# Causal depthwise convolution and GRU scan, each with a residual addition

A Trainium2 kernel in raw Bass, and a series of changes to it. Each change is traced through the code, then its result is given.

The kernel keeps the 512 features as 128 partitions by 4 columns and walks 256 time steps in one unrolled loop per engine. `x1`, the input plus its 16-tap convolution, lives in a 144-step ring: VectorE builds most of it tap by tap from the two `xb` windows, and PE matmuls build parts of the first 48 steps. PE adds input products and recurrent products into six PSUM banks `pg`, which ScalarE seeds with the biases; VectorE transposes them out and runs the gates as two scans per half, ScalarE applies sigmoid and tanh, and GpSimd forms z·h and adds h into `x1` for the store. Nothing orders the engines except explicit semaphores, counted per step, per half and per tap.

## The reference

~~~python
import numpy as np
import jax
import jax.numpy as jnp
def _softmax(x, axis=-1):
    return jax.nn.softmax(x, axis=axis)
def _gelu(x):
    return jax.nn.gelu(x, approximate=True)
def _silu(x):
    return jax.nn.silu(x)
def _sigmoid(x):
    return jax.nn.sigmoid(x)
def _layernorm(x, axis=-1, eps=1e-05):
    m = jnp.mean(x, axis=axis, keepdims=True)
    v = jnp.var(x, axis=axis, keepdims=True)
    return (x - m) / jnp.sqrt(v + eps)
def _scatter_add(tgt, idx, src, axis=0):
    return tgt.at[idx].add(src)
def _segment_sum(src, seg, n):
    return jax.ops.segment_sum(src, seg, n)
kernel_name = 'mk_cond_resid_d2_seqx_r4_ea204d'
def setup_inputs(seed: int=0):
    np.random.seed(seed)
    _w = jnp.asarray
    def _rec_inputs():
        import jax
        import jax.numpy as jnp
        _rk = jax.random.key(seed)
        x = -0.000125 + 0.9999 * jax.random.normal(jax.random.fold_in(_rk, 1), (16, 256, 512), jnp.float32)
        _lenS = 256 - jax.random.randint(jax.random.fold_in(_rk, 7), (16,), 0, max(1, 256 // 4) + 1, jnp.int32)
        _lenS2 = 256 - jax.random.randint(jax.random.fold_in(_rk, 8), (16,), 0, max(1, 256 // 4) + 1, jnp.int32)
        cond_2048 = 0.000782532 + 0.100527 * jax.random.normal(jax.random.fold_in(_rk, 11), (16, 512), jnp.float32)
        return (x, cond_2048)
    x, cond_2048 = _rec_inputs()
    def _L0_cond_setup():
        import jax, jax.numpy as jnp
        import numpy as np
        key = jax.random.key(seed)
        k1, k2 = jax.random.split(key)
        B, T, C, K = (4, 1024, 512, 4)
        x = jax.random.normal(k1, (B, T, C), dtype=jnp.float32)
        w = jax.random.normal(k2, (K, 1, C), dtype=jnp.float32) * 0.1
        return {'x': x, 'w': w}
    _L0_cond_all = _L0_cond_setup()
    _L0_cond_in = {k: v for k, v in _L0_cond_all.items() if k in ()}
    del _L0_cond_all
    def _L1_cond_setup():
        import jax, jax.numpy as jnp
        import numpy as np
        B, T, D = (16, 128, 512)
        key = jax.random.key(seed)
        k0, k1, k2, k3 = jax.random.split(key, 4)
        scale = 1.0 / np.sqrt(D)
        return {'initial_state': jax.random.normal(k0, (B, D), jnp.float32), 'inputs': jax.random.normal(k1, (B, T, D), jnp.float32), 'W_ih': jax.random.normal(k2, (D, 3 * D), jnp.float32) * scale, 'W_hh': jax.random.normal(k3, (D, 3 * D), jnp.float32) * scale, 'b_ih': jnp.zeros((3 * D,), jnp.float32), 'b_hh': jnp.zeros((3 * D,), jnp.float32)}
    _L1_cond_all = _L1_cond_setup()
    _L1_cond_in = {k: v for k, v in _L1_cond_all.items() if k in ('W_ih', 'W_hh', 'b_ih', 'b_hh')}
    del _L1_cond_all
    return {'x': x, 'cond_2048': cond_2048, 'L1_cond_W_ih': _L1_cond_in['W_ih'], 'L1_cond_W_hh': _L1_cond_in['W_hh'], 'L1_cond_b_ih': _L1_cond_in['b_ih'], 'L1_cond_b_hh': _L1_cond_in['b_hh']}
def reference(x, cond_2048, L1_cond_W_ih, L1_cond_W_hh, L1_cond_b_ih, L1_cond_b_hh):
    import jax
    import jax.numpy as jnp
    def _L0_cond_ref(x, w):
        import jax, jax.numpy as jnp
        import numpy as np
        K = w.shape[0]
        C = x.shape[-1]
        y = jax.lax.conv_general_dilated(x, w, window_strides=(1,), padding=[(K - 1, 0)], dimension_numbers=('NHC', 'HIO', 'NHC'), feature_group_count=C)
        return y
    def _L1_cond_ref(initial_state, inputs, W_ih, W_hh, b_ih, b_hh):
        import jax, jax.numpy as jnp
        import numpy as np
        B, T, D = (16, 128, 512)
        def cell(h, x):
            gi = x @ W_ih + b_ih
            gh = h @ W_hh + b_hh
            i_r, i_z, i_n = jnp.split(gi, 3, axis=-1)
            h_r, h_z, h_n = jnp.split(gh, 3, axis=-1)
            r = jax.nn.sigmoid(i_r + h_r)
            z = jax.nn.sigmoid(i_z + h_z)
            n = jnp.tanh(i_n + r * h_n)
            h_new = (1.0 - z) * n + z * h
            return (h_new, h_new)
        xs = jnp.swapaxes(inputs, 0, 1)
        _, hs = jax.lax.scan(cell, initial_state, xs)
        return jnp.swapaxes(hs, 0, 1)
    x = x + _L0_cond_ref(x, cond_2048[:, None, :])
    x = x + _L1_cond_ref(cond_2048, x, L1_cond_W_ih, L1_cond_W_hh, L1_cond_b_ih, L1_cond_b_hh)
    return x
_drawn_inputs = setup_inputs
def setup_inputs(seed=0):
    import zlib
    import numpy as np
    out = dict(_drawn_inputs(seed))
    spreads = {'L1_cond_b_ih': (0.0, 0.1), 'L1_cond_b_hh': (0.0, 0.1)}
    factors = {}
    for name, (base, spread) in spreads.items():
        noise = np.random.default_rng([zlib.crc32(name.encode()), seed]).standard_normal(out[name].shape)
        drawn = base * np.exp(spread * noise) if base else spread * noise
        out[name] = jnp.asarray(drawn.astype(out[name].dtype))
    for name, factor in factors.items():
        out[name] = (out[name] * factor).astype(out[name].dtype)
    return out
~~~

## The kernel

This version passes the check below.

~~~python
import concourse.bass as bass
from concourse import mybir
from contextlib import ExitStack
F32 = mybir.dt.float32
BF16 = mybir.dt.bfloat16
ALU = mybir.AluOpType
ACT = mybir.ActivationFunctionType
P = 128
J, C, D = 4, 4, 32
B, T, F = 16, 256, 512
K = 16
CB = C * B
H = 2
CH = C // H
HB = CH * B
G = 2 * CH
TB = 16
NB = T // TB
BANDED = range(1, C)
NQ = P // G
W2 = 2 * TB
LONG = [(a, min(a + W2, T)) for a in range(W2 + TB, T, W2)]
KEEP = 144
LAP = K - 1 + W2
QT = 4
NT = TB // QT
TAPS = 3 * K
FEW = 4
WARM = 6
LATE = 22
IDLE = {0: 5, 1: 3}
M2 = T // 2
RZ, IN, END = CH * D, 3 * CH * D, 4 * CH * D
Q = 3
THIN = 245
STORES = [(n * TB, (n + 1) * TB) for n in range(NB - 1)] + [(T - 16, T - 8), (T - 8, T - 2), (T - 2, T - 1)]
def build(nc, x, cond, w_ih, w_hh, b_ih, b_hh, out):
    assert J * D == P
    ctx = ExitStack()
    with ctx:
        def sb(name, shape, dt=F32):
            return ctx.enter_context(nc.sbuf_tensor(name, shape, dt))
        def pb(name, n=512):
            return ctx.enter_context(nc.psum_tensor(name, [P, n], F32))
        def sem(name):
            return ctx.enter_context(nc.semaphore(name))
        def halves(name):
            return [sem(f"{name}{f}") for f in range(H)]
        x1 = sb("x1", [P, C, KEEP * B])
        xs = sb("xs", [P, C, TB * B])
        xw = {c: sb(f"xw{c}", [P, NQ, 2, B]) for c in BANDED}
        tz = {c: sb(f"tz{c}", [P, NQ, G * K]) for c in BANDED}
        xb = [sb(f"xb{k}", [P, C, LAP * B]) for k in range(2)]
        cpad = sb("cpad", [P, C, TAPS])
        eye = sb("eye", [P, P])
        wih = sb("wih", [P, C, 3 * C, P])
        whh = sb("whh", [P, C, 4 * F])
        cnd = sb("cnd", [P, C, B])
        bih = sb("bih", [P, 3 * C])
        bhh = sb("bhh", [P, 3 * C])
        bcol = sb("bcol", [P, H, 4, CH])
        bc = sb("bc", [P, H, END])
        pre = sb("pre", [P, B])
        zeros = sb("zeros", [P, 512], BF16)
        gt = sb("gt", [P, H, G, D])
        gn = sb("gn", [P, 2, 2, H, CH, B, 2])
        rz = sb("rz", [P, H, 2, HB, 2])
        an = sb("an", [P, H, HB, 2])
        zcp = sb("zcp", [P, H, 2 * CH, B, 2])
        nzh = sb("nzh", [P, H, 2 * CH, B, 2])
        hp = sb("hp", [P, 2, 2 * C + 1, B, 2])
        pg = [[pb(f"pg{q}{f}") for f in range(H)] for q in range(Q)]
        pcv = [pb(f"pcv{q}") for q in range(2)]
        scratch = nc.dram_tensor("taps", (P, C, TAPS), F32)
        s_cnd = sem("s_cnd")
        s_small = sem("s_small")
        s_xs = sem("s_xs")
        s_wih = [sem(f"s_wih{c}") for c in range(C)]
        s_whh = [sem(f"s_whh{c}") for c in range(C)]
        s_whn = sem("s_whn")
        s_xw = {c: sem(f"s_xw{c}") for c in BANDED}
        s_xe = sem("s_xe")
        s_early = sem("s_early")
        s_xb = [[sem(f"s_xb{k}{c}") for c in range(C)] for k in range(len(LONG))]
        s_scr = sem("s_scr")
        s_tz = {c: sem(f"s_tz{c}") for c in BANDED}
        s_out = [sem(f"s_out{k}") for k in range(len(STORES))]
        s_zero = sem("s_zero")
        s_clear = sem("s_clear")
        s_cp = sem("s_cp")
        s_band = sem("s_band")
        s_bits = sem("s_bits")
        s_bcol = sem("s_bcol")
        s_bc = sem("s_bc")
        s_first = sem("s_first")
        s_eye = sem("s_eye")
        s_dg = sem("s_dg")
        s_c3 = sem("s_c3")
        s_ev = sem("s_ev")
        s_long = sem("s_long")
        s_cv = sem("s_cv")
        s_x1 = sem("s_x1")
        s_seed = halves("s_seed")
        s_gi = halves("s_gi")
        s_tin = halves("s_tin")
        s_gh = halves("s_gh")
        s_trz = halves("s_trz")
        s_tn = halves("s_tn")
        s_rz = halves("s_rz")
        s_zc = halves("s_zc")
        s_zh = halves("s_zh")
        s_an = halves("s_an")
        s_n = halves("s_n")
        s_h = halves("s_h")
        s_o = sem("s_o")
        s_last = sem("s_last")
        s_fin = halves("s_fin")
        block = ctx.enter_context(nc.Block())
        def h_of(t, c):
            return hp[:, (t + 1) % 2, 1:, :, 1].rearrange("p (c u) b -> p u c b", u=2)[:, 0, c]
        def diagonal(lag):
            return xb[0][:, :, :].rearrange("p c n -> p (c n)")[:, lag * P:(lag + 1) * P]
        def chunks(a):
            return a.rearrange("p (c b) -> p c b", b=B)
        def x1_of(c, a, b):
            return x1[:, c, a % KEEP * B:(a % KEEP + b - a) * B]
        def window(k):
            return xb[k % 2]
        def products(t):
            def until(t):
                n = C * (t + 1) if t <= THIN else C * (THIN + 1) + (C - 1) * (t - THIN)
                return 2 * H * C + min(n, H * C * (M2 - 2))
            return range(until(t - 1), until(t))
        def inputs(t):
            return range(t + 2, min(t + 3, T))
        def share(total, steps, t):
            a, b = steps
            return range(total * min(max(t - a, 0), b - a) // (b - a), total * min(max(t + 1 - a, 0), b - a) // (b - a))
        ROUNDS = {1: 4, 2: 6, 3: 9}
        TURNED = {1: (5, 7), 2: (7, 9), 3: (10, 12)}
        EARLY = (1, 12)
        SPANS = [(a - W2 - 4, a - 4) for a, _ in LONG]
        BAND = {1: 0, 2: 2, 3: 4}
        WINDOWS = {1: (1, 3), 2: (3, 5), 3: (5, 7)}
        PIECES = 4
        FIRST = [(lag, c) for lag in range(FEW) for c in range(C - 1)]
        REST = [(lag, c) for lag in range(K) for c in range(C - 1)]
        TAPPED = [(pair, lag) for pair in range(C // 2) for lag in range(K)]
        LEFT, WHOLE, RIGHT = 0, 1, 2
        LONGS = 3 * len(TAPPED)
        def arriving(k, c):
            at = SPANS[k][0] + K * (c // 2) - 3 * (c % 2)
            return (at - 3, at - 1) if k == c == 0 else (at - 6, at - 2)
        @block.sync
        def _(sp):
            def band(c, g):
                if c == BANDED[0] and g == 0:
                    sp.wait_ge(s_scr, 16)
                    sp.wait_ge(s_band, len(BANDED))
                sp.dma_start(tz[c][W2 * g:W2 * (g + 1), :, g * K:(g + 1) * K],
                             bass.AP(scratch, (g * C + c) * TAPS, [[1, W2], [G * C * TAPS, NQ], [1, K]])
                             ).then_inc(s_tz[c], 16)
            def load(c, q):
                i, g = divmod(q, G)
                sp.dma_start(xw[c][W2 * g:W2 * (g + 1), :, i, :],
                             x[:, c, TB * i * B:(TB * i + W2) * B].rearrange("(p e) (w b) -> e w p b", e=G, b=B)[g]
                             ).then_inc(s_xw[c], 16)
            def load_long(k, c, i):
                a, b = LONG[k]
                if i == c == k == 0:
                    sp.wait_ge(s_c3, 1)
                if i == c == 0 and k == 1:
                    sp.wait_ge(s_early, K)
                if i == 0 and k >= 2:
                    sp.wait_ge(s_long, LONGS * (k - 2) + 3 * K * (c // 2 + 1))
                n = (K - 1 + b - a) * B
                at, to = n * i // PIECES, n * (i + 1) // PIECES
                first = (a - K + 1) * B
                sp.dma_start(window(k)[:, c, at:to], x[:, c, first + at:first + to]).then_inc(s_xb[k][c], 16)
            def store(k, c):
                a, b = STORES[k]
                sp.wait_ge(s_o, b)
                sp.dma_start(out[:, c, a * B:b * B], x1_of(c, a, b)).then_inc(s_out[k], 16)
            sp.dma_start(cnd[:, :, :], cond).then_inc(s_cnd, 16)
            sp.dma_start(xs[:, :, :], x[:, :, 0:TB * B]).then_inc(s_xs, 16)
            for c in range(C):
                sp.dma_start(wih[:, c, :, :], w_ih[:, c, :, :]).then_inc(s_wih[c], 16)
            for c in range(C):
                sp.dma_start(whh[:, c, F:], w_hh[:, c, :]).then_inc(s_whh[c], 16)
            sp.wait_ge(s_whh[C - 2], 16)
            sp.dma_start(xb[1][:, 0, :], x[:, 0, B:(W2 + TB) * B]).then_inc(s_xe, 16)
            for t in range(T):
                sp.wait_ge(s_h[0], t + 1)
                for c in BANDED:
                    if t == BAND[c]:
                        for g in range(G):
                            band(c, g)
                    for q in share(2 * G, WINDOWS[c], t):
                        load(c, q)
                for k in range(len(LONG)):
                    for c in range(C):
                        for i in share(PIECES, arriving(k, c), t):
                            load_long(k, c, i)
                for k, (a, b) in enumerate(STORES[:NB - 1]):
                    for c in share(C, (b, b + C), t):
                        store(k, c)
                for k, (a, b) in enumerate(STORES[NB - 1:-1], NB - 1):
                    if b == t:
                        sp.wait_ge(s_o, b)
                        sp.dma_start(out[:, :, a * B:b * B], x1_of(slice(None), a, b)).then_inc(s_out[k], 16)
            a, b = STORES[-1]
            sp.wait_ge(s_o, b)
            sp.dma_start(out[:, :, a * B:b * B], x1_of(slice(None), a, b)).then_inc(s_out[len(STORES) - 1], 16)
            sp.wait_ge(s_o, T)
            sp.dma_start(out[:, 0:CH, (T - 1) * B:], x1_of(slice(0, CH), T - 1, T)).then_inc(s_fin[0], 16)
            sp.wait_ge(s_last, 1)
            sp.dma_start(out[:, CH:, (T - 1) * B:], x1_of(slice(CH, C), T - 1, T)).then_inc(s_fin[1], 16)
            for k in range(len(STORES)):
                sp.wait_ge(s_out[k], 16 * (C if k < NB - 1 else 1))
            for f in range(H):
                sp.wait_ge(s_fin[f], 16)
        @block.gpsimd
        def _(pool):
            pool.memset(cpad[:, :, :], 0.0).then_inc(s_cp, 1)
            pool.memset(eye[:, :], 1.0).then_inc(s_eye, 1)
            pool.wait_ge(s_eye, 1)
            pool.affine_select(eye[:, :], eye[:, :], [[-1, P]], ALU.is_equal, 0.0, base=0,
                               channel_multiplier=1).then_inc(s_eye, 1)
            pool.wait_ge(s_cnd, 16)
            pool.wait_ge(s_cp, 1)
            pool.tensor_copy(cpad[:, :, K:2 * K], cnd[:, :, :]).then_inc(s_cp, 1)
            pool.wait_ge(s_cp, 2)
            pool.tensor_scalar(cpad[:, :, 2 * K - 1:2 * K], cpad[:, :, 2 * K - 1:2 * K], 1.0, None,
                               ALU.add).then_inc(s_cp, 1)
            pool.memset(an[:, :, :, :], 0.0).then_inc(s_zero, 1)
            pool.memset(rz[:, :, :, :, :], 0.0).then_inc(s_zero, 1)
            pool.memset(zcp[:, :, :, :, :], 0.0).then_inc(s_zero, 1)
            pool.memset(nzh[:, :, :, :, :], 0.0).then_inc(s_zero, 1)
            pool.wait_ge(s_bc, H)
            for c in BANDED:
                pool.memset(tz[c][:, :, :], 0.0).then_inc(s_band, 1)
            def add_out(t):
                for f in range(H):
                    pool.wait_ge(s_h[f], t + 2)
                o = x1_of(slice(None), t, t + 1)
                pool.tensor_tensor(o, o, h_of(t, slice(None)), ALU.add).then_inc(s_o, 1)
            for t in range(T):
                for f in range(H):
                    pool.wait_ge(s_rz[f], t + 1)
                    pool.wait_ge(s_h[f], t + 1)
                    pool.tensor_tensor(nzh[:, f, ::2, :, 1], chunks(rz[:, f, 1, :, 1]),
                                       h_of(t - 1, slice(f * CH, (f + 1) * CH)),
                                       ALU.mult).then_inc(s_zh[f], 1)
                    if f == 0 and t:
                        add_out(t - 1)
            pool.wait_ge(s_h[0], T + 1)
            o = x1_of(slice(0, CH), T - 1, T)
            pool.tensor_tensor(o, o, h_of(T - 1, slice(0, CH)), ALU.add).then_inc(s_o, 1)
        @block.tensor
        def _(pe):
            def product(q):
                m, f, c = q // (H * C), q // C % H, q % C
                if m < 2 and f == 0:
                    pe.wait_ge(s_wih[c], 16)
                if m < 2 and c < C - 1:
                    pe.wait_ge(s_first, len(FIRST))
                if c == 0:
                    pe.wait_ge(s_seed[f], m + 1)
                    if FEW <= 2 * m < TB:
                        pe.wait_ge(s_first, len(FIRST) + len(REST))
                    elif TB <= 2 * m < LONG[0][0]:
                        pe.wait_ge(s_x1, NT * len(BANDED))
                        pe.wait_ge(s_early, K)
                    elif 2 * m >= LONG[0][0]:
                        pe.wait_ge(s_long, LONGS * sum(a <= 2 * m for a, _ in LONG))
                for j in range(J):
                    i = pe.matmul(pg[m % Q][f][D * j:D * (j + 1), RZ:END], x1_of(c, 2 * m, 2 * m + 2),
                                  wih[:, c, :, :].rearrange("p (g k) (j d) -> p j g k d", g=3, j=J)
                                  [:, j, :, f * CH:(f + 1) * CH],
                                  start=False, stop=True, skip_group_check=True)
                if c == C - 1:
                    i.then_inc(s_gi[f], 1)
            def recur(t, f, c):
                for j in range(J):
                    i = pe.matmul(pg[t // 2 % Q][f][D * j:D * (j + 1), 0:IN],
                                  hp[:, t % 2, 2 * c + 1 - t % 2:2 * c + 3 - t % 2, :, 1].rearrange("p u b -> p (u b)"),
                                  whh[:, c, 0:3 * F].rearrange("p (g j f n) -> p j f g n", g=3, j=J, f=H)[:, j, f],
                                  start=False, stop=True, skip_group_check=True)
                return i
            def recur_first(f, c):
                hh = hp[:, 0, 2 * c + 1:2 * c + 3, :, 1].rearrange("p u b -> p (u b)")
                for j in range(J):
                    o = pg[0][f][D * j:D * (j + 1), :]
                    pe.matmul(o[:, RZ:IN], hh,
                              whh[:, c, F:3 * F].rearrange("p (g j f n) -> p j f g n", g=2, j=J, f=H)[:, j, f],
                              start=False, stop=True, skip_group_check=True)
                    i = pe.matmul(o[:, 0:RZ], hh,
                                  whh[:, c, 3 * F:].rearrange("p (j f n) -> p j f n", j=J, f=H)[:, j, f],
                                  start=False, stop=True, skip_group_check=True)
                return i
            def turn(c, r):
                k = c - BANDED[0]
                if r == 0:
                    pe.wait_ge(s_xw[c], 128)
                    pe.wait_ge(s_tz[c], 64)
                    if k >= 2:
                        pe.wait_ge(s_x1, NT * (k - 1))
                for j in range(J):
                    i = pe.matmul(pcv[k % 2][D * j:D * (j + 1), r * G * K:(r + 1) * G * K],
                                  xw[c][:, j * NQ // J + r, :, :].rearrange("p i b -> p (i b)"),
                                  tz[c][:, j * NQ // J + r, :], start=True, stop=True)
                if r == NQ // J - 1:
                    i.then_inc(s_cv, 1)
            def tap(lag, w, begin=False):
                return pe.matmul(pcv[0][:, lag * B:TB * B], w, xs[:, C - 1, 0:(TB - lag) * B],
                                 start=begin, stop=lag == K - 1, skip_group_check=True)
            pe.wait_ge(s_clear, 1)
            for q in range(Q):
                for f in range(H):
                    pe.matmul(pg[q][f][:, :], zeros[:, 0:P], zeros[:, :], start=True, stop=True).then_inc(s_bits, 1)
            for _ in range(WARM):
                pe.matmul(pcv[0][:, :], zeros[:, 0:P], zeros[:, :], start=True, stop=True)
            pe.wait_ge(s_xs, 16)
            pe.wait_ge(s_eye, 2)
            tap(0, eye[:, :], True)
            for lag in range(K):
                pe.wait_ge(s_dg, lag + 1)
                i = tap(lag, diagonal(lag))
            i.then_inc(s_c3, 1)
            for c in range(C):
                if c == C - 1:
                    pe.wait_ge(s_ev, 1)
                for m in range(2):
                    for f in range(H):
                        product((m * H + f) * C + c)
            pe.wait_ge(s_tin[0], 1)
            pe.wait_ge(s_tin[1], 1)
            for f in range(H):
                pe.wait_ge(s_h[f], 1)
            for c in range(C):
                pe.wait_ge(s_whh[c], 16)
                if c < C - 1:
                    pe.wait_ge(s_whn, c + 1)
                for f in range(H):
                    if c < C - 1:
                        recur(0, f, c)
                    else:
                        recur_first(f, c).then_inc(s_gh[f], 1)
                for _ in range(IDLE.get(c, 0)):
                    pe.matmul(pcv[0][:, :], zeros[:, 0:P], zeros[:, :], start=True, stop=True)
            pe.wait_ge(s_whn, C)
            for q in products(0):
                product(q)
            for t in range(1, T):
                m = t // 2
                pe.wait_ge(s_h[0], t + 1)
                recur(t, 0, 0)
                recur(t, 0, 1)
                if t % 2 == 0:
                    pe.wait_ge(s_tin[1], m + 1)
                recur(t, 1, 0)
                pe.wait_ge(s_h[1], t + 1)
                recur(t, 0, 2)
                recur(t, 0, 3).then_inc(s_gh[0], 1)
                recur(t, 1, 1)
                recur(t, 1, 2)
                recur(t, 1, 3).then_inc(s_gh[1], 1)
                if t % 2:
                    pe.wait_ge(s_tin[0], min(m + 2, M2))
                for c in range(C):
                    for q in products(t)[c:c + 1]:
                        product(q)
                    for e, at in ROUNDS.items():
                        for r in range(2 * c, 2 * c + 2):
                            if t == at:
                                turn(e, r)
        @block.scalar
        def _(act):
            def seed(m, f):
                if m < Q:
                    act.wait_ge(s_bits, 2 * Q)
                    act.wait_ge(s_bc, H)
                else:
                    act.wait_ge(s_tn[f], 2 * (m - Q) + 2)
                act.activation(pg[m % Q][f][:, 0:END], bc[:, f, :], ACT.Copy).then_inc(s_seed[f], 1)
            act.dma_start(bih[:, :], b_ih).then_inc(s_small, 16)
            act.dma_start(bhh[:, :], b_hh).then_inc(s_small, 16)
            act.wait_ge(s_cp, 3)
            act.dma_start(scratch[:, :, :], cpad[:, :, :]).then_inc(s_scr, 16)
            act.wait_ge(s_eye, 2)
            act.wait_ge(s_cnd, 16)
            for lag in range(K):
                act.activation(diagonal(lag), eye[:, :], ACT.Copy, scale=cnd[:, C - 1, K - 1 - lag:K - lag]).then_inc(s_dg, 1)
            for m in range(Q):
                for f in range(H):
                    seed(m, f)
            act.wait_ge(s_c3, 1)
            act.activation(x1[:, C - 1, 0:TB * B], pcv[0][:, 0:TB * B], ACT.Copy).then_inc(s_ev, 1)
            act.activation(pre[:, :], cnd[:, 0, :], ACT.Sigmoid)
            for c in range(C):
                act.wait_ge(s_whh[c], 16)
                act.activation(whh[:, c, 0:F], whh[:, c, 3 * F:], ACT.Copy).then_inc(s_whn, 1)
            act.wait_ge(s_zero, 4)
            for t in range(T):
                u = slice(t % 2 * B, (t % 2 + 1) * B)
                for f in range(H):
                    act.wait_ge(s_trz[f], t + 1)
                    act.activation(rz[:, f, :, :, 1].rearrange("p g (c b) -> p (g c) b", b=B), gt[:, f, :, u],
                                   ACT.Sigmoid).then_inc(s_rz[f], 1)
                    act.activation(zcp[:, f, ::2, :, 1], gt[:, f, CH:, u],
                                   ACT.Sigmoid, scale=-1.0).then_inc(s_zc[f], 1)
                    act.wait_ge(s_an[f], t + 1)
                    act.activation(nzh[:, f, ::2, :, 0], chunks(an[:, f, :, 1]), ACT.Tanh).then_inc(s_n[f], 1)
                if t % 2 and t // 2 + Q < M2:
                    for f in range(H):
                        seed(t // 2 + Q, f)
        @block.vector
        def _(dve):
            def first(q):
                lag, c = FIRST[q]
                if lag:
                    dve.wait_ge(s_first, q - (C - 1) + 1)
                a, b = lag, FEW
                o = x1[:, c, a * B:b * B]
                dve.scalar_tensor_tensor(o, xs[:, c, (a - lag) * B:(b - lag) * B], cnd[:, c, K - 1 - lag:K - lag],
                                         o if lag else xs[:, c, a * B:b * B], ALU.mult, ALU.add).then_inc(s_first, 1)
            def rest(q):
                lag, c = REST[q]
                if lag:
                    dve.wait_ge(s_first, len(FIRST) + q - (C - 1) + 1)
                a, b = max(FEW, lag), TB
                o = x1[:, c, a * B:b * B]
                dve.scalar_tensor_tensor(o, xs[:, c, (a - lag) * B:(b - lag) * B], cnd[:, c, K - 1 - lag:K - lag],
                                         o if lag else xs[:, c, a * B:b * B], ALU.mult, ALU.add).then_inc(s_first, 1)
            def long(k, i, part):
                pair, lag = TAPPED[i]
                c = 2 * pair + (part != WHOLE)
                a, b = LONG[k]
                half = (b - a) // 2 * B
                lo, hi = {LEFT: (0, half), WHOLE: (0, 2 * half), RIGHT: (half, 2 * half)}[part]
                if lag == 0:
                    dve.wait_ge(s_xb[k][c], 16 * PIECES)
                if i == 0 and part == LEFT and b > KEEP:
                    for n in range(max(a - KEEP, 0) // TB, (b - 1 - KEEP) // TB + 1):
                        dve.wait_ge(s_out[n], 16 * C)
                if lag:
                    dve.wait_ge(s_long, LONGS * k + 3 * (i - 1) + part + 1)
                o, xx = x1_of(c, a, b)[:, lo:hi], window(k)
                now = xx[:, c, (K - 1) * B + lo:(K - 1) * B + hi]
                dve.scalar_tensor_tensor(o, xx[:, c, (K - 1 - lag) * B + lo:(K - 1 - lag) * B + hi],
                                         cnd[:, c, K - 1 - lag:K - lag],
                                         o if lag else now, ALU.mult, ALU.add).then_inc(s_long, 1)
            def tapped(t):
                return [(k, t - at) for k, (at, to) in enumerate(SPANS) if at <= t < to]
            def early(lag):
                if lag:
                    dve.wait_ge(s_early, lag)
                else:
                    dve.wait_ge(s_xe, 16)
                o, xx, n = x1_of(0, TB, TB + W2), xb[1], W2 * B
                dve.scalar_tensor_tensor(o, xx[:, 0, (K - 1 - lag) * B:(K - 1 - lag) * B + n],
                                         cnd[:, 0, K - 1 - lag:K - lag],
                                         o if lag else xx[:, 0, (K - 1) * B:(K - 1) * B + n],
                                         ALU.mult, ALU.add).then_inc(s_early, 1)
            def spread(c, q):
                k = c - BANDED[0]
                if q == 0:
                    dve.wait_ge(s_cv, k + 1)
                lo, hi = K - 1 - q * QT, K - 1 - q * QT - QT
                cols = pcv[k % 2][:, :].rearrange("p (d s) -> p s d", s=K)[:, lo:(hi if hi >= 0 else None):-1, :]
                o = x1[:, c, TB * B:(TB + W2) * B].rearrange("p (i t b) -> p t i b", i=2, b=B)[:, q * QT:(q + 1) * QT]
                dve.transpose(o, cols).then_inc(s_x1, 1)
            def transpose_in(m, f):
                dve.wait_ge(s_gi[f], m + 1)
                dve.transpose(gn[:, m % 2, :, f, :, :, 1].rearrange("p u c b -> p c u b"),
                              pg[m % Q][f][:, IN:END]).then_inc(s_tin[f], 1)
            def transpose_rz(t, f):
                dve.wait_ge(s_gh[f], t + 1)
                dve.transpose(gt[:, f, :, :].rearrange("p c r -> p (c r)"),
                              pg[t // 2 % Q][f][:, RZ:IN]).then_inc(s_trz[f], 1)
            def transpose_n(t, f):
                dve.transpose(gn[:, t // 2 % 2, :, f, :, :, 0].rearrange("p u c b -> p c u b"),
                              pg[t // 2 % Q][f][:, 0:RZ]).then_inc(s_tn[f], 1)
            def scan_n(t, f):
                dve.wait_ge(s_rz[f], t + 1)
                dve.wait_ge(s_tn[f], t + 1)
                dve.wait_ge(s_tin[f], t // 2 + 1)
                dve.tensor_tensor_scan(an[:, f].rearrange("p n s -> p (n s)"),
                                       rz[:, f, 0].rearrange("p n s -> p (n s)"),
                                       gn[:, t // 2 % 2, t % 2, f].rearrange("p c b s -> p (c b s)"),
                                       0.0, ALU.mult, ALU.add).then_inc(s_an[f], 1)
            def scan_h(t, f):
                dve.wait_ge(s_n[f], t + 1)
                dve.wait_ge(s_zh[f], t + 1)
                dve.wait_ge(s_zc[f], t + 1)
                if t > 1:
                    dve.wait_ge(s_o, t - 1)
                a, n = 2 * f * CH + 1, 2 * CH - 1
                dve.tensor_tensor_scan(hp[:, (t + 1) % 2, a:a + n].rearrange("p c b s -> p (c b s)"),
                                       zcp[:, f, 0:n].rearrange("p c b s -> p (c b s)"),
                                       nzh[:, f, 0:n].rearrange("p c b s -> p (c b s)"),
                                       0.0, ALU.mult, ALU.add).then_inc(s_h[f], 1)
            dve.memset(zeros[:, :], 0.0).then_inc(s_clear, 1)
            dve.memset(hp[:, :, :, :, :], 0.0).then_inc(s_clear, 1)
            dve.wait_ge(s_cnd, 16)
            dve.wait_ge(s_clear, 2)
            for f in range(H):
                dve.tensor_copy(h_of(-1, slice(f * CH, (f + 1) * CH)),
                                cnd[:, f * CH:(f + 1) * CH, :]).then_inc(s_h[f], 1)
            dve.wait_ge(s_small, 32)
            dve.tensor_copy(bcol[:, :, 3, :], bih[:, 2 * C:].rearrange("p (f k) -> p f k", f=H)).then_inc(s_bcol, 1)
            dve.tensor_copy(bcol[:, :, 0, :], bhh[:, 2 * C:].rearrange("p (f k) -> p f k", f=H)).then_inc(s_bcol, 1)
            for g in range(2):
                dve.tensor_tensor(bcol[:, :, 1 + g, :], bih[:, g * C:(g + 1) * C].rearrange("p (f k) -> p f k", f=H),
                                  bhh[:, g * C:(g + 1) * C].rearrange("p (f k) -> p f k", f=H),
                                  ALU.add).then_inc(s_bcol, 1)
            dve.wait_ge(s_bcol, 4)
            for f in range(H):
                dve.transpose(bc[:, f, :].rearrange("p (k d) -> p k d", d=D),
                              bcol[:, f].rearrange("p s k -> p (s k)").unsqueeze(2).to_broadcast([P, 4 * CH, D])
                              ).then_inc(s_bc, 1)
            dve.wait_ge(s_xs, 16)
            for q in range(len(FIRST)):
                first(q)
            for q in range(len(REST) - LATE):
                rest(q)
            dve.wait_ge(s_zero, 4)
            transpose_in(0, 0)
            transpose_in(0, 1)
            for q in range(len(REST) - LATE, len(REST)):
                rest(q)
            for t in range(T):
                transpose_rz(t, 0)
                transpose_n(t, 0)
                for i in inputs(t):
                    transpose_in(i // H, i % H)
                scan_n(t, 0)
                transpose_rz(t, 1)
                transpose_n(t, 1)
                scan_h(t, 0)
                scan_n(t, 1)
                for k, i in tapped(t):
                    long(k, i, LEFT)
                scan_h(t, 1)
                for k, i in tapped(t):
                    long(k, i, WHOLE)
                    long(k, i, RIGHT)
                for c, steps in TURNED.items():
                    for q in share(NT, steps, t):
                        spread(c, q)
                for lag in share(K, EARLY, t):
                    early(lag)
            dve.wait_ge(s_h[1], T + 1)
            o = x1_of(slice(CH, C), T - 1, T)
            dve.tensor_tensor(o, o, h_of(T - 1, slice(CH, C)), ALU.add).then_inc(s_last, 1)
    return nc
def kernel(x, cond_2048, L1_cond_W_ih, L1_cond_W_hh, L1_cond_b_ih, L1_cond_b_hh):
    import numpy as np
    import concourse.bacc as bacc
    from concourse.bass_utils import run_bass_kernel_spmd
    def rows(a):
        return np.ascontiguousarray(np.asarray(a).reshape(J, C, D, -1).transpose(0, 2, 1, 3).reshape(P, C, -1))
    def bias(b):
        return np.ascontiguousarray(np.asarray(b).reshape(3, J, C, D).transpose(1, 3, 0, 2).reshape(P, 3 * C))
    w_ih = rows(L1_cond_W_ih).reshape(P, C, 3, J, C, D).transpose(0, 1, 2, 4, 3, 5).reshape(P, C, 3 * C, P)
    arrays = {
        "x": rows(np.asarray(x).transpose(2, 1, 0).reshape(F, T * B)),
        "cond": rows(np.asarray(cond_2048).T),
        "w_ih": np.ascontiguousarray(w_ih),
        "w_hh": rows(L1_cond_W_hh),
        "b_ih": bias(L1_cond_b_ih),
        "b_hh": bias(L1_cond_b_hh),
    }
    nc = bacc.Bacc("TRN2", target_bir_lowering=False, num_devices=1)
    args = [nc.dram_tensor(n, a.shape, F32, kind="ExternalInput").ap() for n, a in arrays.items()]
    out = nc.dram_tensor("out", (P, C, T * B), F32, kind="ExternalOutput").ap()
    build(nc, *args, out)
    r = run_bass_kernel_spmd(nc, [arrays], core_ids=[0])
    got = r.results[0]["out"].reshape(J, D, C, T, B).transpose(4, 3, 0, 2, 1)
    return np.ascontiguousarray(got.reshape(B, T, F))
~~~

## The check

Each version is built for the chip and then run in the instruction-level simulator with its race detector on. The run must end, and the outputs must be finite and agree with the reference within bounds. A version can fail by a data race (a PSUM bank conflict among them), a semaphore race, a deadlock, NaN or inf, wrong values, a read of memory that it has not written, or a refusal by the build. The simulator fills memory that was never written with NaN and refuses most reads of bytes that still belong to an earlier tile.

## Change 1, to the kernel above

~~~diff
--- before.py
+++ after.py
@@ -61,7 +61,7 @@
         bcol = sb("bcol", [P, H, 4, CH])
         bc = sb("bc", [P, H, END])
         pre = sb("pre", [P, B])
-        zeros = sb("zeros", [P, 512], BF16)
+        zeros = sb("zeros", [P, 512], mybir.dt.float32r)
         gt = sb("gt", [P, H, G, D])
         gn = sb("gn", [P, 2, 2, H, CH, B, 2])
         rz = sb("rz", [P, H, 2, HB, 2])
@@ -145,11 +145,9 @@
         PIECES = 4
         FIRST = [(lag, c) for lag in range(FEW) for c in range(C - 1)]
         REST = [(lag, c) for lag in range(K) for c in range(C - 1)]
-        TAPPED = [(pair, lag) for pair in range(C // 2) for lag in range(K)]
-        LEFT, WHOLE, RIGHT = 0, 1, 2
-        LONGS = 3 * len(TAPPED)
+        EVERY = [(lag, c) for c in range(C) for lag in range(K)]
         def arriving(k, c):
-            at = SPANS[k][0] + K * (c // 2) - 3 * (c % 2)
+            at = SPANS[k][0] + W2 // C * c
             return (at - 3, at - 1) if k == c == 0 else (at - 6, at - 2)
         @block.sync
         def _(sp):
@@ -172,7 +170,7 @@
                 if i == c == 0 and k == 1:
                     sp.wait_ge(s_early, K)
                 if i == 0 and k >= 2:
-                    sp.wait_ge(s_long, LONGS * (k - 2) + 3 * K * (c // 2 + 1))
+                    sp.wait_ge(s_long, len(EVERY) * (k - 2) + K * (c + 1))
                 n = (K - 1 + b - a) * B
                 at, to = n * i // PIECES, n * (i + 1) // PIECES
                 first = (a - K + 1) * B
@@ -272,7 +270,7 @@
                         pe.wait_ge(s_x1, NT * len(BANDED))
                         pe.wait_ge(s_early, K)
                     elif 2 * m >= LONG[0][0]:
-                        pe.wait_ge(s_long, LONGS * sum(a <= 2 * m for a, _ in LONG))
+                        pe.wait_ge(s_long, len(EVERY) * sum(a <= 2 * m for a, _ in LONG))
                 for j in range(J):
                     i = pe.matmul(pg[m % Q][f][D * j:D * (j + 1), RZ:END], x1_of(c, 2 * m, 2 * m + 2),
                                   wih[:, c, :, :].rearrange("p (g k) (j d) -> p j g k d", g=3, j=J)
@@ -314,7 +312,7 @@
             def tap(lag, w, begin=False):
                 return pe.matmul(pcv[0][:, lag * B:TB * B], w, xs[:, C - 1, 0:(TB - lag) * B],
                                  start=begin, stop=lag == K - 1, skip_group_check=True)
-            pe.wait_ge(s_clear, 1)
+            pe.wait_ge(s_clear, 3)
             for q in range(Q):
                 for f in range(H):
                     pe.matmul(pg[q][f][:, :], zeros[:, 0:P], zeros[:, :], start=True, stop=True).then_inc(s_bits, 1)
@@ -432,26 +430,21 @@
                 o = x1[:, c, a * B:b * B]
                 dve.scalar_tensor_tensor(o, xs[:, c, (a - lag) * B:(b - lag) * B], cnd[:, c, K - 1 - lag:K - lag],
                                          o if lag else xs[:, c, a * B:b * B], ALU.mult, ALU.add).then_inc(s_first, 1)
-            def long(k, i, part):
-                pair, lag = TAPPED[i]
-                c = 2 * pair + (part != WHOLE)
+            def long(k, q):
+                lag, c = EVERY[q]
                 a, b = LONG[k]
-                half = (b - a) // 2 * B
-                lo, hi = {LEFT: (0, half), WHOLE: (0, 2 * half), RIGHT: (half, 2 * half)}[part]
                 if lag == 0:
                     dve.wait_ge(s_xb[k][c], 16 * PIECES)
-                if i == 0 and part == LEFT and b > KEEP:
+                if q == 0 and b > KEEP:
                     for n in range(max(a - KEEP, 0) // TB, (b - 1 - KEEP) // TB + 1):
                         dve.wait_ge(s_out[n], 16 * C)
                 if lag:
-                    dve.wait_ge(s_long, LONGS * k + 3 * (i - 1) + part + 1)
-                o, xx = x1_of(c, a, b)[:, lo:hi], window(k)
-                now = xx[:, c, (K - 1) * B + lo:(K - 1) * B + hi]
-                dve.scalar_tensor_tensor(o, xx[:, c, (K - 1 - lag) * B + lo:(K - 1 - lag) * B + hi],
+                    dve.wait_ge(s_long, len(EVERY) * k + q)
+                o, xx, n = x1_of(c, a, b), window(k), b - a
+                now = xx[:, c, (K - 1) * B:(K - 1 + n) * B]
+                dve.scalar_tensor_tensor(o, xx[:, c, (K - 1 - lag) * B:(K - 1 - lag + n) * B],
                                          cnd[:, c, K - 1 - lag:K - lag],
                                          o if lag else now, ALU.mult, ALU.add).then_inc(s_long, 1)
-            def tapped(t):
-                return [(k, t - at) for k, (at, to) in enumerate(SPANS) if at <= t < to]
             def early(lag):
                 if lag:
                     dve.wait_ge(s_early, lag)
@@ -500,10 +493,13 @@
                                        zcp[:, f, 0:n].rearrange("p c b s -> p (c b s)"),
                                        nzh[:, f, 0:n].rearrange("p c b s -> p (c b s)"),
                                        0.0, ALU.mult, ALU.add).then_inc(s_h[f], 1)
-            dve.memset(zeros[:, :], 0.0).then_inc(s_clear, 1)
             dve.memset(hp[:, :, :, :, :], 0.0).then_inc(s_clear, 1)
+            dve.wait_ge(s_clear, 1)
+            dve.tensor_copy(zeros[:, 0:256], hp[:, :, 1:, :, :].rearrange("p a b c d -> p a (b c d)")[:,0, 0:256]).then_inc(s_clear, 1)
+            dve.wait_ge(s_clear, 2)
+            dve.tensor_copy(zeros[:, 256:512], hp[:, :, 1:, :, :].rearrange("p a b c d -> p a (b c d)")[:,0, 0:256]).then_inc(s_clear, 1)
             dve.wait_ge(s_cnd, 16)
-            dve.wait_ge(s_clear, 2)
+            dve.wait_ge(s_clear, 3)
             for f in range(H):
                 dve.tensor_copy(h_of(-1, slice(f * CH, (f + 1) * CH)),
                                 cnd[:, f * CH:(f + 1) * CH, :]).then_inc(s_h[f], 1)
@@ -532,24 +528,22 @@
             for t in range(T):
                 transpose_rz(t, 0)
                 transpose_n(t, 0)
-                for i in inputs(t):
-                    transpose_in(i // H, i % H)
                 scan_n(t, 0)
                 transpose_rz(t, 1)
                 transpose_n(t, 1)
                 scan_h(t, 0)
                 scan_n(t, 1)
-                for k, i in tapped(t):
-                    long(k, i, LEFT)
+                for i in inputs(t):
+                    transpose_in(i // H, i % H)
                 scan_h(t, 1)
-                for k, i in tapped(t):
-                    long(k, i, WHOLE)
-                    long(k, i, RIGHT)
                 for c, steps in TURNED.items():
                     for q in share(NT, steps, t):
                         spread(c, q)
                 for lag in share(K, EARLY, t):
                     early(lag)
+                for k, steps in enumerate(SPANS):
+                    for q in share(len(EVERY), steps, t):
+                        long(k, q)
             dve.wait_ge(s_h[1], T + 1)
             o = x1_of(slice(CH, C), T - 1, T)
             dve.tensor_tensor(o, o, h_of(T - 1, slice(CH, C)), ALU.add).then_inc(s_last, 1)
~~~

The change makes `zeros` float32r, filled by two `tensor_copy` calls from `hp`, replaces the three-part `long` taps with whole-width `EVERY` taps at new load times, and moves `transpose_in` after `scan_n(t, 1)`. Two things are to be checked: whether all of `zeros` is written as valid float32r before PE reads it, and whether the `s_long` counts order every `xb` reload, tap and product.

`hp` holds 9 × 16 × 2 = 288 words per half, and its `memset` makes `s_clear` 1. The first `tensor_copy` waits for 1, reads words 32 to 287 of half 0, fills `zeros[:, 0:256]` and makes 2; the second waits for 2, fills `zeros[:, 256:512]` and makes 3. PE opens with `pe.wait_ge(s_clear, 3)`, and DVE waits for 3 before writing `h_of(-1)`. All 512 columns therefore hold zeros converted to float32r.

`EVERY` has 64 taps per window, column by column, two per step. A tap with a lag waits for 64k + q, all earlier taps. VectorE's queue is strict FIFO (the Trainium skill, "PSUM — Partial Sum Buffer"), so 64(k − 2) + 16(c + 1) in `load_long` means that column c of window k − 2, the last reader of those `xb` bytes, is done.

A window's last taps run at step a − 5; its first product, at PE step a − 4, waits for 64(k + 1). The moved `transpose_in` handles index t + 2, which `scan_n` needs at step t + 1 or later. Every count is reachable and ordered.

Verdict: it passes the check.

Result: the version passed the check.

## Change 2, on top of change 1

~~~diff
--- before.py
+++ after.py
@@ -61,7 +61,7 @@
         bcol = sb("bcol", [P, H, 4, CH])
         bc = sb("bc", [P, H, END])
         pre = sb("pre", [P, B])
-        zeros = sb("zeros", [P, 512], mybir.dt.float32r)
+        zeros = sb("zeros", [P, 512], BF16)
         gt = sb("gt", [P, H, G, D])
         gn = sb("gn", [P, 2, 2, H, CH, B, 2])
         rz = sb("rz", [P, H, 2, HB, 2])
@@ -312,7 +312,7 @@
             def tap(lag, w, begin=False):
                 return pe.matmul(pcv[0][:, lag * B:TB * B], w, xs[:, C - 1, 0:(TB - lag) * B],
                                  start=begin, stop=lag == K - 1, skip_group_check=True)
-            pe.wait_ge(s_clear, 3)
+            pe.wait_ge(s_clear, 1)
             for q in range(Q):
                 for f in range(H):
                     pe.matmul(pg[q][f][:, :], zeros[:, 0:P], zeros[:, :], start=True, stop=True).then_inc(s_bits, 1)
@@ -493,13 +493,10 @@
                                        zcp[:, f, 0:n].rearrange("p c b s -> p (c b s)"),
                                        nzh[:, f, 0:n].rearrange("p c b s -> p (c b s)"),
                                        0.0, ALU.mult, ALU.add).then_inc(s_h[f], 1)
+            dve.memset(zeros[:, :], 0.0).then_inc(s_clear, 1)
             dve.memset(hp[:, :, :, :, :], 0.0).then_inc(s_clear, 1)
-            dve.wait_ge(s_clear, 1)
-            dve.tensor_copy(zeros[:, 0:256], hp[:, :, 1:, :, :].rearrange("p a b c d -> p a (b c d)")[:,0, 0:256]).then_inc(s_clear, 1)
+            dve.wait_ge(s_cnd, 16)
             dve.wait_ge(s_clear, 2)
-            dve.tensor_copy(zeros[:, 256:512], hp[:, :, 1:, :, :].rearrange("p a b c d -> p a (b c d)")[:,0, 0:256]).then_inc(s_clear, 1)
-            dve.wait_ge(s_cnd, 16)
-            dve.wait_ge(s_clear, 3)
             for f in range(H):
                 dve.tensor_copy(h_of(-1, slice(f * CH, (f + 1) * CH)),
                                 cnd[:, f * CH:(f + 1) * CH, :]).then_inc(s_h[f], 1)
~~~

The change returns `zeros` to BF16, clears it with a `memset` ahead of the one on `hp`, drops the two copies from `hp`, and lowers the `s_clear` waits to 1 and 2. Two things are to be checked: whether `s_clear` at 1 implies that all of `zeros` is written, and whether `hp` is fully cleared before `h_of(-1)` is copied in.

`dve.memset(zeros[:, :], 0.0)` is now the first VectorE instruction and the `memset` of `hp` the second; each adds 1 to `s_clear`, and nothing else does. VectorE's queue is strict FIFO (the Trainium skill, "PSUM — Partial Sum Buffer"), so the first increment belongs to `zeros`, all 512 BF16 columns of it. PE passes `pe.wait_ge(s_clear, 1)` before its first matmul on `zeros`, and no later line writes `zeros`. The `WARM` and `IDLE` matmuls come after that same wait.

The second `memset` covers all 2 × 9 × 16 × 2 = 576 words of `hp`. `dve.wait_ge(s_clear, 2)` needs both increments, and it stands before the two `tensor_copy` calls into `h_of(-1)`, whose `s_h` increments release PE and GpSimd.

The full clear matters beyond the initial state. `scan_h` writes positions 1 to 3 and 5 to 7, while `recur` also reads 0, 4 and 8 as its zero partner; only the `memset` writes those three. They are zero before `s_h` reaches 1, so both places hold.

Verdict: it passes the check.

Result: the version passed the check.

## Change 3, on top of change 1

~~~diff
--- before.py
+++ after.py
@@ -61,7 +61,7 @@
         bcol = sb("bcol", [P, H, 4, CH])
         bc = sb("bc", [P, H, END])
         pre = sb("pre", [P, B])
-        zeros = sb("zeros", [P, 512], mybir.dt.float32r)
+        zeros = sb("zeros", [P, 512], BF16)
         gt = sb("gt", [P, H, G, D])
         gn = sb("gn", [P, 2, 2, H, CH, B, 2])
         rz = sb("rz", [P, H, 2, HB, 2])
@@ -132,7 +132,11 @@
                 return 2 * H * C + min(n, H * C * (M2 - 2))
             return range(until(t - 1), until(t))
         def inputs(t):
-            return range(t + 2, min(t + 3, T))
+            if t == 0:
+                return range(2, 4)
+            if t < T - 6:
+                return range(t + 3, t + 4)
+            return range(t + 2, min(t + 3, T)) if t > T - 6 else range(0)
         def share(total, steps, t):
             a, b = steps
             return range(total * min(max(t - a, 0), b - a) // (b - a), total * min(max(t + 1 - a, 0), b - a) // (b - a))
~~~

The change returns `zeros` to BF16, still filled by two `tensor_copy` calls from `hp`, and reschedules `inputs` so that most input transposes run one step earlier. Two things are to be checked: whether `s_gi` can reach each `transpose_in` wait without PE needing later DVE work, and whether each `transpose_in` overwrites its `gn` half only after the last `scan_n` reading it.

Up to step 245 PE step t issues the four products of index t + 4, so index t + 3 is complete from PE step t - 1. After 245 there are three products per step: indices 250, 251 and 252 end in PE steps 247, 248 and 249, and 253 to 255 in 251 to 253. Those are exactly the DVE steps that take them, with none at 250. Within a step the products follow `recur`, and PE waits for `s_h` of step t - 1, older seeds, `x1` pieces finished in earlier DVE steps, and `s_tin` for index t + 1 (`s_tin[0]` at odd t, `s_tin[1]` at even t), taken in an earlier step. `s_gi` arrives without later DVE work.

Index 2m + f writes half `m % 2` of `gn`, last read by `scan_n(2m - 3, f)`. For f = 0 the call falls in step 2m - 3 at the earliest, after `scan_n(t, 1)`; `scan_h(t, 0)` has already waited for `s_n[0]`, which follows that scan's `s_an[0]`. For f = 1 it falls at least one step later than the reader.

`zeros` in BF16 gets 256 columns from each `tensor_copy`, and PE waits for `s_clear` at 3.

Verdict: it passes the check.

Result: the version passed the check.

## Change 4, on top of change 3

~~~diff
--- before.py
+++ after.py
@@ -61,7 +61,7 @@
         bcol = sb("bcol", [P, H, 4, CH])
         bc = sb("bc", [P, H, END])
         pre = sb("pre", [P, B])
-        zeros = sb("zeros", [P, 512], BF16)
+        zeros = sb("zeros", [P, 512], mybir.dt.float32r)
         gt = sb("gt", [P, H, G, D])
         gn = sb("gn", [P, 2, 2, H, CH, B, 2])
         rz = sb("rz", [P, H, 2, HB, 2])
@@ -316,7 +316,7 @@
             def tap(lag, w, begin=False):
                 return pe.matmul(pcv[0][:, lag * B:TB * B], w, xs[:, C - 1, 0:(TB - lag) * B],
                                  start=begin, stop=lag == K - 1, skip_group_check=True)
-            pe.wait_ge(s_clear, 3)
+            pe.wait_ge(s_clear, 1)
             for q in range(Q):
                 for f in range(H):
                     pe.matmul(pg[q][f][:, :], zeros[:, 0:P], zeros[:, :], start=True, stop=True).then_inc(s_bits, 1)
~~~

The change declares `zeros` as float32r again, filled by the two `tensor_copy` calls from `hp`, and lowers PE's opening wait on `s_clear` from 3 to 1. Two things are to be checked: whether `tensor_copy` gives `zeros` contents that the float32r matmuls accept, and whether `s_clear` at 1 implies that both halves of `zeros` are written.

Both `tensor_copy` calls read float32 words of `hp` that the `memset` has cleared and write columns of `zeros`, converting to its declared float32r. The matmuls take `zeros[:, 0:P]` and `zeros[:, :]`, so both operands have that same dtype. The contents and types fit.

`s_clear` is raised three times: to 1 by the `memset` of `hp`, to 2 by the copy into `zeros[:, 0:256]`, to 3 by the copy into `zeros[:, 256:512]`. The first copy itself waits for 1. PE now also waits for 1, so one event releases both the copy on DVE and the matmul into `pg[0][0]` on PE. That matmul reads columns 0 to 511 while neither half is known to be written. DVE's wait for 3 orders only DVE. The read collides first with the copy of columns 0 to 255, and the upper copy is just as unordered.

The outputs do not depend on the values in `zeros`, since everything computed from `zeros` is overwritten by `seed`, `tap` and `turn` or never read. The check rejects the unordered read itself, a data race on `zeros`.

Verdict: it fails with a data race.

Result: the version failed with a data race.

~~~text
RaceCondition: Single-core race (core 0)
READ(zeros) without proper synchronization with prior op WRITE(zeros) which is DVE instruction #2, but this READ is only synchronized with DVE instructions through #1.
Prior Instruction I-19877 : DVE TensorCopy wait:S[s_clear]>=1 out=[dt.float32r@zeros_set:[[512, 128], [1, 256]]] in=[dt.float32@hp_set+32:[[576, 128], [1, 256]]]  update:S[s_clear]++1
Current Instruction I-2967 :  PE Matmult wait:S[s_clear]>=1 out=[dt.float32@pg00_set:[[512, 128], [1, 512]]] in=[dt.float32r@zeros_set:[[512, 128], [1, 512]], dt.float32r@zeros_set:[[512, 128], [1, 128]]] start_tensor_calc=True stop_tensor_calc=True tile_size=(128, 128) tile_position=(0, 0)  update:S[s_bits]++1
~~~
